# A change to a kernel

A Trainium2 kernel in raw Bass. Each change is traced through the code before it is run; then its result is given, and at the end why.

## The inputs

From the reference program:

~~~python
kernel_name = 'mk_early_fusion_embed_d1_tok_img768_r4_8785c7'
~~~

The reference program's inputs, by name, type and shape:

~~~text
x: float32 [64, 3, 224, 224]
x_txt: int32 [64, 77]
L0_tok_W: float32 [192, 768]
L0_tok_b: float32 [192]
L0_tok_class_token: float32 [192]
L0_tok_pos_emb: float32 [197, 192]
L0_txt_emb: float32 [8000, 192]
L0_txt_Wq: float32 [64, 192]
L0_txt_bq: float32 [192]
L0_txt_Wk: float32 [64, 192]
L0_txt_bk: float32 [192]
L0_txt_Wv: float32 [64, 192]
L0_txt_bv: float32 [192]
L0_txt_Wf: float32 [192, 192]
L0_txt_bf: float32 [192]
L0_txt_g1: float32 [192]
L0_txt_b1: float32 [192]
L0_txt_g2: float32 [192]
L0_txt_b2: float32 [192]
L0_attn_Wq: float32 [192, 256]
L0_attn_Wk: float32 [192, 256]
L0_attn_Wv: float32 [192, 256]
L0_attn_Wo: float32 [256, 192]
L0_attn_Wg: float32 [192, 192]
L0_ffn_ln_w: float32 [192]
L0_ffn_w_router: float32 [192, 16]
L0_ffn_wi: float32 [16, 192, 768]
L0_ffn_wo: float32 [16, 768, 192]
~~~

## The kernel

This version passes the check below. Parts that the changes do not touch are left out, as marked.

~~~python
from contextlib import ExitStack
import numpy as np
import concourse.bass as bass
from concourse import mybir
F32 = mybir.dt.float32
I32 = mybir.dt.int32
BF16 = mybir.dt.bfloat16
ALU = mybir.AluOpType
ACT = mybir.ActivationFunctionType
AX = mybir.AxisListType
ds = bass.ds
BATCH = 64
TXT = 77
IMG = 196
SEQ = 1 + IMG + TXT
D = 192
D0, D1 = 128, 64
# ... lines 18 to 26 left out
FCOL = 4 * TXT
PAIR = 256
IPAIRS = BATCH * IMG // PAIR
IRING = 3
FSTEPS = BATCH // 4
BN_EPS = 1e-5
LN_EPS = 1e-5
C_OFF = (0, 99, 197)
C_LEN = (99, 98, 77)
CH = 99
NC_ = 3
PADT = C_OFF[2] + CH
KD = D // 96
AH, AD = 4, 64
# ... lines 41 to 49 left out
ROW = 2 * D + 4
# ... lines 51 to 54 left out
        self.engine, self.sem, self.base, self.n = engine, sem, 0, 0
# ... lines 56 to 69 left out
    def sb(self, name, shape, dt=F32):
        return self.ctx.enter_context(self.nc.sbuf_tensor(f"{self.prefix}_{name}", shape, dt))
    def ps(self, name, shape, dt=F32):
        return self.ctx.enter_context(self.nc.psum_tensor(f"{self.prefix}_{name}", shape, dt))
    def sem(self, name):
        return self.ctx.enter_context(self.nc.semaphore(f"{self.prefix}_{name}"))
def text_phase(nc, io, h, aff2, ident, image_dram, sems):
    with ExitStack() as ctx:
        S = Scope(nc, ctx, "t")
        S.sem = lambda name: sems.sem(f"t_{name}")
# ... lines 80 to 89 left out
        wf = S.sb("wf", [128, 2, D])
        vecs = S.sb("vecs", [128, 5, 2])
# ... lines 92 to 103 left out
        stats = S.sb("stats", [128, 2, BATCH // 4, 6])
        mv = S.sb("mv", [128, 2, 2])
        var_eps = S.sb("var_eps", [128, 2])
        rstd = S.sb("rstd", [128, 2])
# ... lines 108 to 114 stand in the diff
        ps_s = S.ps("scores", [128, 4, 512])
# ... lines 116 to 121 stand in the diff
        loaded, const_ready = S.sem("loaded"), S.sem("const_ready")
        ids_ready, ids_copied = S.sem("ids_ready"), S.sem("ids_copied")
        gathered = [S.sem("gathered0"), S.sem("gathered1")]
        rows_turned, embedded, cleared = S.sem("rows_turned"), S.sem("embedded"), S.sem("cleared")
        aff1_ready, aff2_ready = S.sem("aff1_ready"), S.sem("aff2_ready")
        var_ready, rstd_ready = S.sem("var_ready"), S.sem("rstd_ready")
        base_low, base_high = S.sem("base_low"), S.sem("base_high")
        staged, projected, q_made, k_made = S.sem("staged"), S.sem("projected"), S.sem("q_made"), S.sem("k_made")
        v_projected, v_made = S.sem("v_projected"), S.sem("v_made")
        scored, topped, lower_done, turned, exp_done = (S.sem("scored"), S.sem("topped"), S.sem("lower_done"), S.sem("turned"),
# ... lines 132 to 134 left out
        t_ready, f_ready, u_made, u_ready = S.sem("t_ready"), S.sem("f_ready"), S.sem("u_made"), S.sem("u_ready")
# ... lines 136 to 138 left out
        image_made, image_copied = S.sem("image_made"), S.sem("image_copied")
        image_out = [S.sem("image_out0"), S.sem("image_out1")]
        PAIRS = BATCH // 2
        def cols(b, n=1):
            return ds(b * TXT, n * TXT)
# ... lines 144 to 152 left out
        def has(b, ahead):
            return not isinstance(b, int) or 0 <= b + ahead < BATCH
# ... lines 155 to 157 left out
        def _(sp):
# ... lines 159 to 170 left out
            sp.dma_start(wf[:], io["Wf"]).then_inc(loaded, 16)
            sp.dma_start(vecs[:], io["vecs"]).then_inc(loaded, 16)
# ... lines 173 to 178 left out
        def _(pool):
# ... lines 180 to 182 left out
            with pool.Fori(0, BATCH // (2 * GATHERS)) as j:
                for par in range(2):
                    b = 2 * GATHERS * j + par * GATHERS
                    pool.wait_ge(rows_turned, b + GATHERS)
                    pool.tensor_copy(ids_now[:, par, :], ids_ok[:, ds(b, GATHERS)]).then_inc(ids_copied, 1)
                    pool.wait_ge(ids_copied, 2 * j + par + 1)
                    pool.sem_inc(passed_pool, 1)
# ... lines 190 to 194 left out
            def stage(b, par):
                pool.tensor_copy(hqk[:, par, :], h[:, 0, cols(b, 2)])
                pool.tensor_copy(hv[0:SLICE, par, :], h[0:D1, 1, cols(b, 2)]).then_inc(staged, 1)
            def turn(b, n, pair, k, quad):
                if k % 2 == 1 and has(b, 3):
                    pool.wait_ge(projected, pair + 1)
                    pool.wait_ge(v_projected, n + 1)
                    carry(pool, passed_pool)
                    stage(b + 3, k // 2)
                if has(b, -2):
                    add(b - 2, n - 2, pair, k % 2)
            def add(b, n, pair, par):
                pool.wait_ge(inverted, n + 1)
                pool.wait_ge(o_out, n + 1)
                carry(pool, passed_pool)
                if par:
                    pool.tensor_tensor(share[0:D1, 2, :], o_sb[0:D1, 2, :], inv[0:D1, 2, :], ALU.mult)
                pool.tensor_tensor(share[:, par, :], o_sb[:, par, :], inv[:, par, :], ALU.mult).then_inc(shared, 1)
                pool.wait_ge(shared, n + 1)
                if par:
                    carry(pool, passed_pool)
                    pool.tensor_tensor(share[0:D1, 3, :], o_sb[D1:128, 2, :], inv[D1:128, 2, :], ALU.mult).then_inc(shifted, 1)
                    pool.wait_ge(shifted, pair)
                carry(pool, passed_pool)
                if par:
                    pool.tensor_tensor(h[0:D1, 1, cols(b - 1)], h[0:D1, 1, cols(b - 1)], share[0:D1, 2, :], ALU.add)
# ... lines 221 to 231 stand in the diff
                    pool.tensor_tensor(rstd[:], var_eps[:], minus_half[:], ALU.pow).then_inc(rstd_ready, 1)
        @block.scalar
        def _(act):
            act.wait_ge(loaded, 16 * LOADS)
            act.wait_ge(cleared, 4)
            for u in range(IPAIRS):
# ... lines 238 to 240 left out
                act.activation(image[:, u % 2, :, :], (ps_q, ps_k)[u % 2][:, 0:2 * D].rearrange("p (a n) -> p a n", a=2),
                               ACT.Copy).then_inc(image_copied, 1)
                act.wait_ge(image_copied, u + 1)
                act.dma_start(image_dram[u * PAIR:(u + 1) * PAIR, :].rearrange("(a p) n -> p a n", p=128),
                              image[:, u % 2, :, :]).then_inc(image_out[u % 2], 16)
            def q_relu(pair, par):
                act.wait_ge(projected, pair + 1)
                for c in range(3):
                    a = act.activation(q_sb[:, par, c, :], ps_q[:, 2 * c * TXT:2 * (c + 1) * TXT], ACT.Relu,
                                       bias=qk_bias[:, 0, c:c + 1], scale=float(D) ** -0.5)
                a.then_inc(q_made, 1)
            def k_relu(pair, par):
                act.wait_ge(projected, pair + 1)
                for c in range(3):
                    a = act.activation(k_sb[:, par, c, :], ps_pt[:, 0, 2 * c * TXT:2 * (c + 1) * TXT], ACT.Relu,
                                       bias=qk_bias[:, 1, c:c + 1])
                a.then_inc(k_made, 1)
# ... lines 258 to 263 left out
            def exp(n, slot):
                act.wait_ge(turned, n + 1)
                act.activation(pt[0:TXT, slot, :, :].rearrange("p (f g) t -> p f (g t)", f=2), ps_pt[0:TXT, :, 0:2 * SC],
                               ACT.Exp).then_inc(exp_done, 1)
            def take_o(n, par):
                act.wait_ge(inverted, n + 1)
                if not isinstance(n, int) or n >= 2:
                    act.wait_ge(added, n - 1)
                act.activation(o_sb[:, par:1 + 2 * par, :], o_ps[:, par:1 + 2 * par, :], ACT.Copy).then_inc(o_out, 1)
            def turn(b, n, pair, k, quad):
                if k % 2 == 0 and has(b, 2):
                    k_relu(pair + 1, 1 - k // 2)
                if k % 2 == 1 and has(b, 0):
                    v_relu(n - 1, (k + 3) % 4)
                if has(b, -3):
                    take_o(n - 3, (k + 1) % 2)
                if k % 2 == 0 and has(b, 2):
                    q_relu(pair + 1, 1 - k // 2)
                if has(b, -1):
                    exp(n - 1, (k + 3) % 4)
# ... lines 284 to 298 stand in the diff
                        act.activation(tb[0:D1, par, 1, :], h[0:D1, 1, ds(q * FCOL, FCOL)], ACT.Identity,
                                       scale=aff1[0:D1, 0, 1:2], bias=aff1[0:D1, 1, 1:2]).then_inc(t_ready, 1)
            for q in range(2):
                act.wait_ge(image_out[q], 16 * ((IPAIRS + 1 - q) // 2))
        @block.tensor
        def _(pe):
            pe.sem_inc(rows_turned, 2 * GATHERS)
            pe.wait_ge(wt_in, 16)
            def turn_rows(b):
# ... lines 308 to 310 left out
                pe.wait_ge(embedded, b + 1)
                pe.transpose(ps_s[:, g % 2, 0:TXT], rows[:, par, g, 0:D0], ident[0:TXT, 0:TXT])
                pe.transpose(ps_s[0:D1, g % 2, TXT:2 * TXT], rows[:, par, g, D0:D], ident[0:TXT, 0:TXT]).then_inc(rows_turned, 1)
            def image_rows(u):
                pe.wait_ge(patches_in[u % IRING], 16 * (u // IRING + 1))
                if u >= 2:
                    pe.wait_ge(image_copied, u - 1)
                for a in range(2):
                    for k in range(KP):
                        mm = pe.matmul((ps_q, ps_k)[u % 2][:, a * D:(a + 1) * D], xk[:, u % IRING, a, k, :], wt[:, k, :],
                                       start=(k == 0), stop=(k == KP - 1))
                mm.then_inc(image_made, 1)
            for u in range(IPAIRS):
                image_rows(u)
                for b in range(max(0, 2 * u - 4), min(2 * u - 2, BATCH)):
                    turn_rows(b)
            pe.wait_ge(loaded, 16 * LOADS)
            pe.wait_ge(cleared, 4)
            def project(pair, par):
                pe.wait_ge(staged, pair + 1)
                for c in range(3):
                    t = slice(2 * c * TXT, 2 * (c + 1) * TXT)
                    pe.matmul(ps_q[:, t], wqk[0:SLICE, c, :], hqk[0:SLICE, par, :], start=True, stop=True)
                    mm = pe.matmul(ps_pt[:, 0, t], wqk[SLICE:128, c, :], hqk[SLICE:128, par, :], start=True, stop=True)
                mm.then_inc(projected, 1)
            def project_v(par):
                for i in range(2):
                    pe.matmul(ps_q[0:TXT, i * D:(i + 1) * D], hv[:, par, i * TXT:(i + 1) * TXT], wv[:],
                              start=True, stop=True).then_inc(v_projected, 1)
            def keep_busy(n):
                for _ in range(n):
                    pe.matmul(ps_pt[:, 1, 0:2 * D], ident[:], wf[:].rearrange("p c d -> p (c d)"), start=True, stop=True)
            def scores(k):
                t = slice((k % 2) * TXT, (k % 2 + 1) * TXT)
                for c in range(3):
                    for r in range(4):
                        g = slice(32 * r, 32 * r + 32)
                        mm = pe.matmul(ps_s[0:TXT, r, c * TXT:(c + 1) * TXT], q_sb[g, k // 2, c, t], k_sb[g, k // 2, c, t],
                                       start=True, stop=True)
                mm.then_inc(scored, 1)
            def turn_scores(par, keys):
                for head in (6, 7, 8, 9, 10, 11, 0, 1, 2, 3, 4, 5):
                    c, r = head // 4, head % 4
                    if head == 0 and keys is not None:
                        pe.wait_ge(k_made, keys)
                    mm = pe.transpose(ps_pt[0:TXT, head // 6, (head % 6) * TXT:(head % 6 + 1) * TXT], lowered[0:TXT, par, r, c, :],
                                      ident[0:TXT, 0:TXT])
                mm.then_inc(turned, 1)
            def mix(k):
# ... lines 360 to 365 left out
                    return mm
                mm = pairs(k % 2, [(k, g) for g in range(4)])
                if k % 2:
# ... lines 369 to 390 stand in the diff
                        pe.wait_ge(lower_done, n)
                    if has(b, -2):
                        pe.wait_ge(exp_done, n - 1)
                    turn_scores((k + 1) % 2, pair + 2 if k % 2 == 0 and has(b, 2) else None)
                if has(b, -2):
                    pe.wait_ge(exp_done, n - 1)
                    if has(b, -3):
                        pe.wait_ge(inverted, n - 2)
                        pe.wait_ge(o_out, n - 2)
                    if k % 2 == 0:
                        pe.wait_ge(v_made, 2 * pair)
                    mix((k + 2) % 4)
                if k % 2 == 0 and has(b, 0):
                    pe.wait_ge(q_made, pair + (2 if has(b, 2) else 1))
                    project_v(k // 2)
            for layer in range(LAYERS):
                pe.wait_ge(aff2_ready, layer + 1)
# ... lines 408 to 421 stand in the diff
            ch.step(dve.memset(one_cols[:], 0.0))
            dve.memset(v_sb[:], 0.0).then_inc(cleared, 1)
            dve.memset(hv[D1:128, :, :], 0.0)
            dve.memset(pt[:], 0.0).then_inc(cleared, 1)
            dve.memset(tb[:], 0.0).then_inc(cleared, 1)
            ch.settle()
# ... lines 428 to 434 stand in the diff
            ch.step(dve.tensor_tensor(ids_wrapped[:], ids[:], ids_low[:], ALU.add))
            ch.settle()
            dve.tensor_scalar(ids_ok[:], ids_wrapped[:], 0.0, float(VOCAB - 1), ALU.max, ALU.min).then_inc(ids_ready, 1)
            dve.tensor_scalar(qk_bias[:, 0, :], qk_bias[:, 0, :], float(D) ** -0.5, None, ALU.mult)
            dve.memset(aff2[:, 0, :], 1.0)
            ch.step(dve.memset(aff2[:, 1, :], 0.0))
            ch.step(dve.memset(mv[:], 1.0))
            ch.settle()
            with dve.Fori(0, BATCH // 2) as j:
                for par in range(2):
                    b = 2 * j + par
                    dve.wait_ge(rows_turned, b + 2 * GATHERS + 1)
                    dve.scalar_tensor_tensor(out=h[:, 0, cols(b)], in0=ps_s[:, par, 0:TXT], scalar=2.0,
                                             in1=pos[:, 0, :], op0=ALU.mult, op1=ALU.add)
                    dve.scalar_tensor_tensor(out=h[0:D1, 1, cols(b)], in0=ps_s[0:D1, par, TXT:2 * TXT], scalar=2.0,
                                             in1=pos[0:D1, 1, :], op0=ALU.mult, op1=ALU.add).then_inc(embedded, 1)
            dve.wait_ge(embedded, BATCH + 2)
            dve.sem_inc(aff2_ready, 1)
            wide = [TXT, 4, 3, TXT]
            def lower(n, par):
# ... lines 455 to 458 left out
                dve.tensor_tensor(lowered[:, par, :, :, :], s, top[:, par, :, :].unsqueeze(3).to_broadcast(wide),
                                  ALU.subtract).then_inc(lower_done, 1)
# ... lines 461 to 465 left out
            def measure(quad, n):
                dve.wait_ge(added, n + 1)
                dve.bn_stats(out=stats[:, 0, ds(quad, 1), :], in_=h[:, 0, cols(4 * quad, 4)])
                dve.bn_stats(out=stats[0:D1, 1, ds(quad, 1), :], in_=h[0:D1, 1, cols(4 * quad, 4)]).then_inc(z_ready, 1)
            def turn(b, n, pair, k, quad):
                if has(b, 0):
                    lower(n, k % 2)
                if has(b, -2):
                    invert(n - 2, k % 2)
                if k == 2 and has(b, -6):
                    measure(quad - 1, n - 3)
            def affine(aff, count, which, n, ready):
                dve.bn_aggr(out=mv[:, 0, :], in_=stats[:, 0, 0:count, :].rearrange("p n s -> p (n s)"))
                ch.step(dve.bn_aggr(out=mv[0:D1, 1, :], in_=stats[0:D1, 1, 0:count, :].rearrange("p n s -> p (n s)")))
# ... lines 480 to 482 left out
                ch.step(dve.tensor_tensor(aff[:, 0, :], vecs[:, which, :], rstd[:], ALU.mult))
                ch.settle()
                ch.step(dve.tensor_tensor(shift[:], mv[:, :, 0], aff[:, 0, :], ALU.mult))
                ch.settle()
# ... lines 487 to 508 stand in the diff
                dve.sem_inc(passed_dve, 1)
                affine(aff2, FSTEPS, 3, 2 * layer + 2, aff2_ready)
            dve.wait_ge(aff2_ready, LAYERS + 1)
def carry(engine, sem):
    engine.sem_inc(sem, 1)
def fusion_phase(nc, io, out, txt, txt_aff, ident, image_dram, rows_dram, table_dram, run, wo_low, wo_high, expert_i, offs_i, sems):
    with ExitStack() as ctx:
        S = Scope(nc, ctx, "f")
        S.sem = lambda name: sems.sem(f"f_{name}")
        image = S.sb("image", [CH, 2, 2, D])
        tx = S.sb("tx", [128, 2, TXT])
        posb = S.sb("pos_bias", [CH, 2, D])
        bias = S.sb("bias", [CH, 2, D])
# ... lines 522 to 551 left out
        xT = S.sb("xT", [128, 2, 2, PADT])
        e_sb = S.sb("e", [128, 4, SEQ])
        r_sb = S.sb("r", [128, 4, SEQ])
        qk = S.sb("qk", [128, 2, 4, PADT])
        va = S.sb("va", [128, 2, NC_, AH, AD + 1])
        th = S.sb("th", [CH, 2, NC_, D])
        at = S.sb("at", [128, AH, PADT])
        kt = S.sb("kt", [CH, 2, DIM])
        st = S.sb("st", [128, 2, 2, AD + 1])
        den, rden = S.sb("den", [CH, 2, 2 * NC_]), S.sb("rden", [CH, 2, 2 * NC_])
        o = S.sb("o", [CH, 2 * NC_, 2, AD])
        oT = S.sb("oT", [128, 2, PADT])
        gated = S.sb("gated", [CH, NC_, D])
        ln2 = S.sb("ln2", [CH, NC_, D])
        rt = S.sb("rt", [CH, 2, NC_, ROW])
        nT = S.sb("nT", [128, 2, PADT])
# ... lines 568 to 571 left out
        first = S.sb("first", [CH, NC_])
# ... lines 573 to 580 left out
        CUM = NC_ * RW
        loaded, made, filled = S.sem("loaded"), S.sem("made"), S.sem("filled")
        image_in = [S.sem("image_in0"), S.sem("image_in1")]
        at_done = [S.sem("at_done0"), S.sem("at_done1")]
# ... lines 585 to 591 stand in the diff
         vg_done, vg_ready, masked, num_done, o_ready, oT_turned, oT_ready, oT_high, y_done, h2_ready,
         var2, rstd2, rms_ready, l_ready, normed, base_ready, nT_turned, nT_ready, lg_done, ex_in, ex_ready,
         rp_ready, hot_ready, cum_done, slots_ready, ob_ready, pool_chain, chain, passed_dve, passed_pool) = (S.sem(n) for n in (
             "h_ready", "text_ready", "var1", "rstd1", "ln1", "xT_turned", "xT_lo", "xT_hi", "qk_done",
             "qk_read", "fm", "vg_done", "vg_ready", "masked", "num_done", "o_ready", "oT_turned", "oT_ready", "oT_high",
             "y_done", "h2_ready", "var2", "rstd2", "rms_ready", "l_ready", "normed", "base_ready", "nT_turned",
# ... lines 598 to 604 stand in the diff
        passed_sp = S.sem("passed_sp")
        block = ctx.enter_context(nc.Block())
        rows_v = rows_dram.rearrange("(b t) n -> b t n", t=SEQ)
# ... lines 608 to 615 stand in the diff
            sp.dma_start(wr[:], io["w_router"]).then_inc(loaded, 16)
            sp.dma_start(lnw[:], io["ln_w"].partition_broadcast(CH)).then_inc(loaded, 16)
            sp.dma_start(mask[:], io["mask"]).then_inc(loaded, 16)
            sp.dma_start(rank[:], io["rank"]).then_inc(loaded, 16)
# ... lines 620 to 631 stand in the diff
                for n in range(NC_):
                    rows = slice(0, C_LEN[n])
                    sp.dma_start(rows_v[ds(b, 1), C_OFF[n]:C_OFF[n] + C_LEN[n], :].rearrange("b t n -> (b t) n"),
                                 rt[rows, q, n, :]).then_inc(rows_out[q], 16)
                    sp.dma_start(out[ds(b, 1), C_OFF[n]:C_OFF[n] + C_LEN[n], :].rearrange("b t n -> (b t) n"),
                                 ob[rows, q, n, :]).then_inc(rows_out[q], 16)
            LAG = 5
# ... lines 639 to 645 stand in the diff
                    sp.dma_start(wo_low[:, e, :, :], io["wo"][:, e, 0:FC // 2, :]).then_inc(wo_in, 16)
                if b % 8 == 1 and 8 < b <= BATCH + 1:
                    e = b // 8 - 1
                    sp.wait_ge(tx_made, b - 1)
                    for e1 in (e, e + EXP // 2):
                        sp.dma_start(wo_high[:, e1, :, :], io["wo"][:, e1, FC // 2:FC, :]).then_inc(wo_in, 16)
            sp.wait_ge(wo_in, 16 * 2 * EXP)
            for q in range(2):
# ... lines 654 to 667 stand in the diff
            pool.memset(none[:], 0.0).then_inc(made, 1)
            pool.iota(tid[:], [[CH, NC_]], base=0, channel_multiplier=1, allow_small_or_imprecise_dtypes=True).then_inc(made, 1)
            pool.wait_ge(made, MADE)
            pool.wait_ge(loaded, 16 * LOADS)
            pool.wait_ge(filled, 16)
            ch = Chain(pool, pool_chain)
            def turn(i, p4, a, b1, b2, c, d):
                p2 = p4 % 2
                if c:
# ... lines 677 to 679 left out
                    ch.step(pool.tensor_tensor(ms1[:], mv2[:, :, 1], rs2[:], ALU.mult))
                    ch.settle()
                    ch.step(pool.tensor_tensor(ms2[:], ms1[:], rs2[:], ALU.mult))
                    ch.settle()
                    carry(pool, passed_pool)
# ... lines 685 to 696 left out
                if c:
                    q = 1 - p2
                    pool.wait_ge(normed, i - 2)
                    pool.tensor_tensor(rt[:, q, :, D:2 * D], h[:, (p4 + 1) % 4, :, :], ln2[:], ALU.add).then_inc(base_ready, 1)
# ... lines 701 to 709 left out
                if c:
# ... lines 711 to 717 left out
                    pool.tensor_tensor(ob[:, q, :, :], ob[:, q, :, :], rt[:, q, :, D:2 * D], ALU.add).then_inc(ob_ready, 1)
            turns(pool, turn)
            for q in range(2):
                pool.wait_ge(slots_out[q], 16 * NC_ * (BATCH // 2))
        @block.scalar
        def _(act):
            act.wait_ge(made, MADE)
            def turn(i, p4, a, b1, b2, c, d):
                p2 = p4 % 2
                if a:
# ... lines 728 to 730 left out
                    act.activation(tx[0:D1, 1, :], txt[0:D1, 1, i * TXT:(i + 1) * TXT], ACT.Identity,
                                   scale=txt_aff[0:D1, 0, 1:2], bias=txt_aff[0:D1, 1, 1:2]).then_inc(tx_made, 1)
                if b1:
                    q = 1 - p2
                    for n in range(4):
# ... lines 736 to 738 left out
                        act.activation(r_sb[:, n, :], B[3 + n][:, 0:SEQ], ACT.Relu).then_inc(qk_read, 1)
# ... lines 740 to 745 left out
                if b2:
                    act.wait_ge(st_done, i - 1)
                    act.activation(st[:], B[0][:, 0:4 * (AD + 1)].rearrange("p (g n e) -> p g n e", g=2, n=2), ACT.Copy).then_inc(st_ready, 1)
                if b1:
                    act.wait_ge(vg_done, 4 * (i - 1) + 1)
                    act.activation(va[0:CH, q, 0:2, :, 0:AD], B[3][0:CH, :].rearrange("p (c h e) -> p c h e", c=2, h=AH), ACT.Copy).then_inc(vg_ready, 1)
                    act.wait_ge(vg_done, 4 * (i - 1) + 2)
                    act.activation(va[0:CH, q, 2, :, 0:AD], B[4][0:CH, 0:DIM].rearrange("p (h e) -> p h e", h=AH), ACT.Copy).then_inc(vg_ready, 1)
                    act.wait_ge(vg_done, 4 * (i - 1) + 3)
                    act.activation(th[:, q, 0:2, :], B[5][0:CH, 0:2 * D].rearrange("p (c n) -> p c n", c=2), ACT.Tanh, scale=0.5).then_inc(vg_ready, 1)
                    act.wait_ge(vg_done, 4 * (i - 1) + 4)
                    act.activation(th[:, q, 2, :], B[6][0:CH, 0:D], ACT.Tanh, scale=0.5).then_inc(vg_ready, 1)
                if c:
                    act.wait_ge(nT_turned, i - 2)
                    act.activation(nT[:, 0, 0:SEQ], B[1][:, 0:SEQ], ACT.Copy)
                    act.activation(nT[0:D1, 1, 0:SEQ], B[2][0:D1, 0:SEQ], ACT.Copy).then_inc(nT_ready, 1)
# ... lines 762 to 768 left out
                if a:
                    act.wait_ge(xT_turned, i + 1)
                    act.activation(xT[0:D1, p2, 1, 0:SEQ], B[6][0:D1, 0:SEQ], ACT.Copy)
                    act.activation(xT[D1:128, p2, 1, 0:SEQ], B[6][0:D1, 0:SEQ], ACT.Copy).then_inc(xT_hi, 1)
                if b2:
                    act.wait_ge(oT_turned, i - 1)
                    act.activation(oT[:, 0, 0:SEQ], B[1][:, 0:SEQ], ACT.Copy).then_inc(oT_ready, 1)
# ... lines 776 to 783 left out
        def _(pe):
            pe.wait_ge(loaded, 16 * LOADS)
            pe.wait_ge(made, MADE)
# ... lines 787 to 845 left out
            def values_gate(m, p2, attended):
                parts = [(0, 0, wv, DIM, 0), (0, DIM, wv, DIM, 1), (1, 0, wv, DIM, 2), (2, 0, wg, D, 0), (2, D, wg, D, 1), (3, 0, wg, D, 2)]
                def part(j, level, rows, start):
# ... lines 849 to 862 left out
                part(1, 1, low, False).then_inc(vg_done, 1)
                part(4, 1, high, False)
                part(2, 1, low, False).then_inc(vg_done, 1)
                part(5, 1, high, False).then_inc(vg_done, 2)
# ... lines 867 to 896 left out
            def turn(i, p4, a, b1, b2, c, d):
# ... lines 898 to 903 left out
                if a:
# ... lines 905 to 908 left out
                    pe.transpose(B[1][0:TXT, D0:D], tx[0:D1, 1, :], ident[0:D1, 0:D1]).then_inc(tx_turned, 1)
# ... lines 910 to 914 left out
                if c:
# ... lines 916 to 918 left out
                    turned(rt[:, q2, :, :], B[1], B[2]).then_inc(nT_turned, 1)
# ... lines 920 to 946 left out
                if b2:
                    pe.wait_ge(oT_ready, i - 1)
                    pe.wait_ge(oT_high, i - 1)
                    for n in range(NC_):
                        bank, col = (B[2], n * D) if n < 2 else (B[1], 0)
                        for k in range(2):
                            mm = pe.matmul(bank[0:CH, col:col + D], oT[:, k, C_OFF[n]:C_OFF[n] + CH], wo[:, k, :],
# ... lines 954 to 961 left out
        @block.vector
        def _(dve):
            ch = Chain(dve, chain)
# ... lines 965 to 970 stand in the diff
            ch.step(dve.tensor_copy(tri[:], mask[:, 0:CH]))
            ch.step(dve.tensor_scalar(run[:], rank[:, 0, :], -float(REGION), float(REGION * EXP - 1), ALU.mult, ALU.add))
            ch.settle()
            ch.step(dve.tensor_scalar(tid[:, 2:3], tid[:, 2:3], float(C_OFF[2] - 2 * CH - 0), None, ALU.add))
            ch.settle()
            ch.step(dve.tensor_scalar(tid[:], tid[:], -float(SEQ), None, ALU.add))
            ch.settle()
            def turn(i, p4, a, b1, b2, c, d):
# ... lines 979 to 981 left out
                def masks():
                    for g in range(2):
                        for r in range(2):
                            dve.wait_ge(at_done[r], 2 * (i - 2) + g + 1)
                        dve.tensor_tensor(at[0:CH, 2 * g:2 * g + 2, 0:SEQ], quad[0:CH, 2 * g:2 * g + 2, 0:SEQ],
                                          mask[:].unsqueeze(1).to_broadcast([CH, 2, SEQ]), ALU.mult).then_inc(masked, 1)
# ... lines 988 to 1015 left out
                if c:
                    dve.wait_ge(l_ready, i - 2)
                    dve.wait_ge(rms_ready, i - 2)
                    if not isinstance(i, int) or i >= 5:
                        dve.wait_ge(rows_out[q2], 48 * (i - 3 - (1 - p2)) if not isinstance(i, int) else 96 * ((i - 3) // 2))
# ... lines 1021 to 1026 left out
                if a:
# ... lines 1028 to 1031 left out
                    dve.wait_ge(image_in[p2], 32 * (i // 2 + 1))
                    dve.tensor_tensor(h[:, p4, 0:2, :], image[:, p2, :, :], posb[:], ALU.add).then_inc(h_ready, 1)
                    dve.wait_ge(h_ready, i + 2)
# ... lines 1035 to 1045 left out
                if d:
# ... lines 1047 to 1061 left out
                    if not isinstance(i, int) or i >= 6:
                        dve.wait_ge(slots_out[p2], 24 * (i - 4 - p2) if not isinstance(i, int) else 48 * ((i - 4) // 2))
                    dve.tensor_tensor(tid_i[:, p2, :], tid[:], none[:], ALU.add)
                    dve.tensor_tensor(slot[:, p2, :], slot0[:], over[:], ALU.add).then_inc(slots_ready, 1)
                if b2:
# ... lines 1067 to 1072 left out
                    dve.tensor_tensor(o[:].rearrange("p j r e -> p r j e"), num[:, :, :, 0:AD],
                                      rden[:].unsqueeze(3).to_broadcast([CH, 2, 2 * NC_, AD]), ALU.mult).then_inc(o_ready, 1)
                if a:
                    dve.wait_ge(xT_turned, i + 1)
                    dve.tensor_copy(xT[:, p2, 0, 0:SEQ], B[5][:, 0:SEQ]).then_inc(xT_lo, 1)
                if b2:
                    dve.wait_ge(oT_turned, i - 1)
                    dve.tensor_copy(oT[:, 1, 0:SEQ], B[2][:, 0:SEQ]).then_inc(oT_high, 1)
                if c:
# ... lines 1082 to 1093 left out
                    dve.tensor_tensor(hot[:], rank[:], first[:].unsqueeze(2).to_broadcast(wide), ALU.is_equal).then_inc(hot_ready, 1)
# ... lines 1095 to 1097 left out
                    dve.reciprocal(rt[:, q2, :, 2 * D:2 * D + 1].rearrange("p c o -> p (c o)"), esum[:]).then_inc(rp_ready, 1)
                if b2:
# ... lines 1100 to 1105 left out
                    dve.scalar_tensor_tensor(out=h[:, (p4 + 2) % 4, :, :], in0=gated[:], scalar=0.5, in1=h[:, (p4 + 2) % 4, :, :],
                                             op0=ALU.mult, op1=ALU.add).then_inc(h2_ready, 1)
# ... lines 1108 to 1134 left out
def moe_phase(nc, io, out, ident, rows_dram, table_dram, wo_low, wo_high, expert_i, offs_i, sems):
    with ExitStack() as ctx:
        S = Scope(nc, ctx, "m")
        S.sem = lambda name: sems.sem(f"m_{name}")
# ... lines 1139 to 1153 left out
        made = S.sem("made")
# ... lines 1155 to 1158 left out
        (x_turned, xa_ready, xr_ready, up_done, hT_lo, hT_hi, y_done, finished, passed_sp, passed_pool) = (S.sem(n) for n in (
# ... lines 1160 to 1164 left out
        def _(sp):
            def load_ids(t, p, before):
# ... lines 1167 to 1170 left out
                sp.dma_start(idt[:, p:p + 1], table_dram[ds(off, TILE), :]).then_inc(ids_in[p], 16)
# ... lines 1172 to 1186 left out
        def _(pool):
            pool.memset(g[:], 0.0).then_inc(made, 1)
            pool.wait_ge(made, 1)
            def gather(t, j, p):
# ... lines 1191 to 1194 left out
                pool.indirect_dma_start(
                    out=g[:, p, :], out_offset=None, in_=rows_dram,
                    in_offset=bass.IndirectOffsetOnAxis(ap=idt[:, p:p + 1], axis=0),
                    bounds_check=BATCH * SEQ - 1, oob_is_err=False).then_inc(rows_in[p], 16)
            def scatter(t, p):
                pool.wait_ge(finished, t + 1)
                carry(pool, passed_pool)
                pool.indirect_dma_start(
                    out=out.rearrange("b t n -> (b t) n"), out_offset=bass.IndirectOffsetOnAxis(ap=idt[:, p:p + 1], axis=0),
                    in_=ob[:, p, :], in_offset=None,
                    bounds_check=BATCH * SEQ - 1, oob_is_err=False).then_inc(rows_out[p], 16)
# ... lines 1206 to 1222 left out
        def _(act):
            def load_up(t, w):
                e = act.value_load(expert_i[0:1, ds(t, 1)], min_val=0, max_val=EXP - 1)
                act.dma_start(wi[:, w, :], io["wi"][ds(e, 1), :, :].rearrange("e p f -> (e p) f")).then_inc(w_in[w], 16)
# ... lines 1227 to 1252 left out
        def _(pe):
            def turn_x(t, j, p):
                pe.wait_ge(rows_in[p], 16 * j + 16)
                pe.transpose(ps_x[0][:, 0:TILE], g[:, p, 0:D0], ident[:])
                pe.transpose(ps_x[1][0:D1, 0:TILE], g[:, p, D0:D], ident[:]).then_inc(x_turned, 1)
# ... lines 1258 to 1299 left out
        def _(dve):
            dve.wait_ge(made, 1)
# ... lines 1302 to 1305 left out
            def x_copy(t):
                dve.wait_ge(x_turned, t + 1)
                dve.tensor_copy(xr[0:D1, :], ps_x[1][0:D1, 0:TILE])
                dve.tensor_copy(xr[D1:128, :], ps_x[1][0:D1, 0:TILE]).then_inc(xr_ready, 1)
            def finish(t, p, before):
# ... lines 1311 to 1313 left out
                dve.scalar_tensor_tensor(out=ob[:, p, :], in0=ps_y[:, 0:D], scalar=g[:, p, 2 * D:2 * D + 1], in1=g[:, p, D:2 * D],
                                         op0=ALU.mult, op1=ALU.add).then_inc(finished, 1)
# ... lines 1316 to 1333 left out
def build(nc, io, out):
    with ExitStack() as ctx:
        S = Scope(nc, ctx, "g")
# ... lines 1337 to 1343 left out
        made = S.sem("made")
        with nc.Block() as block:
            @block.gpsimd
            def _(pool):
                pool.memset(ident[:], 0.0).then_inc(made, 1)
                pool.wait_ge(made, 1)
                pool.affine_select(out=ident[:], in_=ident[:], compare_op=ALU.not_equal, fill=1.0, base=0,
                                   pattern=[[-1, 128]], channel_multiplier=1).then_inc(made, 1)
                pool.wait_ge(made, 2)
# ... lines 1353 to 1360 left out
def layout(inputs):
# ... lines 1362 to 1385 left out
    vecs = np.zeros((128, 5, 2), f)
# ... lines 1387 to 1399 left out
    tb = np.zeros((2 * CH, D), f)
    tb[0] = a["L0_tok_class_token"]
# ... lines 1402 to 1432 left out
~~~

## The check

Each version is built for the chip and then run in the instruction-level simulator with its race detector on. The run must end, and the outputs must be finite and agree with the reference within bounds. A version can fail by a data race, a semaphore race, a deadlock, NaN or inf, wrong values, a read of memory that it has not written, or a refusal by the build. The simulator fills memory that was never written with NaN and refuses most reads of bytes that still belong to an earlier tile.

## Change 1, to the kernel above

~~~diff
--- before.py
+++ after.py
@@ -108,7 +108,7 @@
         minus_half = S.sb("minus_half", [128, 2])
         shift = S.sb("shift", [128, 2])
         aff1 = S.sb("aff1", [128, 2, 2])
-        tb = S.sb("tb", [128, 2, 2, FCOL])
+        tb = S.sb("tb", [128, 4, 2, FCOL])
         wt = S.sb("w_tok", [128, KP, D])
         xk = S.sb("patches", [128, IRING, 2, KP, 128])
         image = S.sb("image", [128, 2, 2, D])
@@ -116,6 +116,7 @@
         ps_pt = S.ps("probsT", [128, 2, 512])
         ps_q = S.ps("q_bank", [128, 512])
         ps_k = S.ps("k_bank", [128, 512])
+        F_PS = [(ps_s[:, 0, :], ps_s[:, 2, :]), (ps_s[:, 1, :], ps_s[:, 3, :]), (ps_pt[:, 0, :], ps_pt[:, 1, :]), (ps_q, ps_k)]
         SC = 3 * TXT
         o_ps = ps_k[:, 0:SC].rearrange("p (s t) -> p s t", s=3)
         d_ps = ps_k[:, SC:2 * SC].rearrange("p (s t) -> p s t", s=3)
@@ -221,11 +222,17 @@
                     pool.tensor_tensor(h[0:D1, 1, cols(b)], h[0:D1, 1, cols(b)], share[0:D1, 3, :], ALU.add)
                 pool.tensor_tensor(h[:, 0, cols(b)], h[:, 0, cols(b)], share[:, par, :], ALU.add).then_inc(added, 1)
             for layer in range(LAYERS):
-                pool.wait_ge(base_low, layer + 1)
-                pool.wait_ge(base_high, layer + 1)
+                if layer:
+                    pool.wait_ge(base_low, 2 * layer - 1)
+                    pool.wait_ge(base_high, 2 * layer - 1)
+                else:
+                    pool.wait_ge(embedded, BATCH + 2)
                 carry(pool, passed_pool)
                 stage(0, 0)
                 stage(2, 1)
+                if layer:
+                    pool.wait_ge(base_low, 2 * layer)
+                    pool.wait_ge(base_high, 2 * layer)
                 turns(pool, layer, turn)
                 for k in range(2):
                     pool.wait_ge(var_ready, 2 * layer + k + 1)
@@ -284,15 +291,19 @@
             for layer in range(LAYERS):
                 n0, pair0 = layer * BATCH, layer * PAIRS
                 act.wait_ge(aff2_ready, layer + 1)
-                act.activation(h[:, 0, :], h[:, 0, :], ACT.Identity, scale=aff2[:, 0, 0:1],
-                               bias=aff2[:, 1, 0:1]).then_inc(base_low, 1)
+                if layer:
+                    act.activation(h[:, 0, cols(0, 4)], h[:, 0, cols(0, 4)], ACT.Identity, scale=aff2[:, 0, 0:1],
+                                   bias=aff2[:, 1, 0:1]).then_inc(base_low, 1)
                 q_relu(pair0, 0)
                 k_relu(pair0, 0)
+                if layer:
+                    act.activation(h[:, 0, cols(4, BATCH - 4)], h[:, 0, cols(4, BATCH - 4)], ACT.Identity, scale=aff2[:, 0, 0:1],
+                                   bias=aff2[:, 1, 0:1]).then_inc(base_low, 1)
                 turns(act, layer, turn)
                 act.wait_ge(aff1_ready, layer + 1)
-                with act.Fori(0, FSTEPS // 2) as j:
-                    for par in range(2):
-                        q = 2 * j + par
+                with act.Fori(0, FSTEPS // 4) as j:
+                    for par in range(4):
+                        q = 4 * j + par
                         act.wait_ge(u_made, layer * FSTEPS + q + 1)
                         act.activation(tb[:, par, 0, :], h[:, 0, ds(q * FCOL, FCOL)], ACT.Identity,
                                        scale=aff1[:, 0, 0:1], bias=aff1[:, 1, 0:1])
@@ -369,22 +380,22 @@
                     mm = pairs(2, [(b4, g) for b4 in (k - 1, k) for g in (4, 5)])
                 mm.then_inc(mixed, 1)
             def turn(b, n, pair, k, quad):
+                if has(b, 0) and not has(b, -1):
+                    pe.wait_ge(q_made, pair + 1)
+                    pe.wait_ge(k_made, pair + 1)
+                    scores(k)
                 if k % 2 == 0 and has(b, 2):
                     if has(b, -2):
                         pe.wait_ge(v_made, 2 * pair)
                         pe.wait_ge(exp_done, n - 1)
-                    else:
-                        pe.wait_ge(q_made, pair + 1)
-                        pe.wait_ge(k_made, pair + 1)
                     project(pair + 1, 1 - k // 2)
                     if not has(b, -1):
                         keep_busy(4)
-                if has(b, 0):
+                if has(b, 0) and has(b, -1):
                     if k % 2 == 0:
                         pe.wait_ge(q_made, pair + 1)
                         pe.wait_ge(k_made, pair + 1)
-                    if has(b, -1):
-                        pe.wait_ge(lower_done, n)
+                    pe.wait_ge(lower_done, n)
                     scores(k)
                 if has(b, -1):
                     if not has(b, 0):
@@ -408,14 +419,15 @@
                 keep_busy(6)
                 project(layer * PAIRS, 0)
                 turns(pe, layer, turn)
-                with pe.Fori(0, FSTEPS // 2) as j:
-                    for par in range(2):
-                        pe.wait_ge(t_ready, layer * FSTEPS + 2 * j + par + 1)
+                with pe.Fori(0, FSTEPS // 4) as j:
+                    for par in range(4):
+                        pe.wait_ge(t_ready, layer * FSTEPS + 4 * j + par + 1)
                         lo, hi = tb[:, par, 0, :], tb[:, par, 1, :]
-                        pe.matmul(ps_s[:, par, 0:FCOL], wf[:, 0, 0:D0], lo, start=True, stop=False)
-                        pe.matmul(ps_s[:, par, 0:FCOL], wf[:, 1, 0:D0], hi, start=False, stop=True)
-                        pe.matmul(ps_s[0:D1, 2 + par, 0:FCOL], wf[:, 0, D0:D], lo, start=True, stop=False)
-                        pe.matmul(ps_s[0:D1, 2 + par, 0:FCOL], wf[:, 1, D0:D], hi, start=False, stop=True).then_inc(f_ready, 1)
+                        first, second = F_PS[par]
+                        pe.matmul(first[:, 0:FCOL], wf[:, 0, 0:D0], lo, start=True, stop=False)
+                        pe.matmul(first[:, 0:FCOL], wf[:, 1, 0:D0], hi, start=False, stop=True)
+                        pe.matmul(second[0:D1, 0:FCOL], wf[:, 0, D0:D], lo, start=True, stop=False)
+                        pe.matmul(second[0:D1, 0:FCOL], wf[:, 1, D0:D], hi, start=False, stop=True).then_inc(f_ready, 1)
         @block.vector
         def _(dve):
             ch = Chain(dve, dve_chain)
@@ -428,7 +440,7 @@
             dve.memset(one_cols[:, 0, 0:HD], 1.0)
             dve.memset(one_cols[:, 1, HD:2 * HD], 1.0).then_inc(cleared, 1)
             dve.sem_inc(embedded, 2)
-            dve.sem_inc(u_made, 2)
+            dve.sem_inc(u_made, 4)
             dve.wait_ge(loaded, 16 * LOADS)
             ch.step(dve.tensor_scalar(ids_low[:], ids[:], 0.0, float(VOCAB), ALU.is_lt, ALU.mult))
             ch.settle()
@@ -487,22 +499,24 @@
                 dve.tensor_tensor(aff[:, 1, :], vecs[:, which + 1, :], shift[:], ALU.subtract).then_inc(ready, 1)
             for layer in range(LAYERS):
                 dve.wait_ge(aff2_ready, layer + 1)
-                dve.tensor_scalar(h[0:D1, 1, :], h[0:D1, 1, :], aff2[0:D1, 0, 1:2], aff2[0:D1, 1, 1:2],
-                                  ALU.mult, ALU.add).then_inc(base_high, 1)
+                if layer:
+                    for part in (cols(0, 4), cols(4, BATCH - 4)):
+                        dve.tensor_scalar(h[0:D1, 1, part], h[0:D1, 1, part], aff2[0:D1, 0, 1:2], aff2[0:D1, 1, 1:2],
+                                          ALU.mult, ALU.add).then_inc(base_high, 1)
                 turns(dve, layer, turn)
                 dve.wait_ge(z_ready, (layer + 1) * (BATCH // 4))
                 dve.sem_inc(passed_dve, 1)
                 affine(aff1, BATCH // 4, 1, 2 * layer + 1, aff1_ready)
-                with dve.Fori(0, FSTEPS // 2) as j:
-                    for par in range(2):
-                        q = 2 * j + par
+                with dve.Fori(0, FSTEPS // 4) as j:
+                    for par in range(4):
+                        q = 4 * j + par
                         dve.wait_ge(f_ready, layer * FSTEPS + q + 1)
-                        dve.scalar_tensor_tensor(out=h[:, 0, ds(q * FCOL, FCOL)], in0=ps_s[:, par, 0:FCOL], scalar=vecs[:, 0, 0:1],
+                        dve.scalar_tensor_tensor(out=h[:, 0, ds(q * FCOL, FCOL)], in0=F_PS[par][0][:, 0:FCOL], scalar=vecs[:, 0, 0:1],
                                                  in1=tb[:, par, 0, :], op0=ALU.add, op1=ALU.add)
-                        dve.scalar_tensor_tensor(out=h[0:D1, 1, ds(q * FCOL, FCOL)], in0=ps_s[0:D1, 2 + par, 0:FCOL],
+                        dve.scalar_tensor_tensor(out=h[0:D1, 1, ds(q * FCOL, FCOL)], in0=F_PS[par][1][0:D1, 0:FCOL],
                                                  scalar=vecs[0:D1, 0, 1:2], in1=tb[0:D1, par, 1, :], op0=ALU.add,
                                                  op1=ALU.add).then_inc(u_made, 1)
-                        dve.wait_ge(u_made, layer * FSTEPS + q + 3)
+                        dve.wait_ge(u_made, layer * FSTEPS + q + 5)
                         dve.bn_stats(out=stats[:, 0, ds(q, 1), :], in_=h[:, 0, ds(q * FCOL, FCOL)])
                         dve.bn_stats(out=stats[0:D1, 1, ds(q, 1), :], in_=h[0:D1, 1, ds(q * FCOL, FCOL)]).then_inc(u_ready, 1)
                 dve.wait_ge(u_ready, (layer + 1) * FSTEPS)
@@ -585,7 +599,7 @@
         kt_turned, kt_ready, st_done, st_ready = S.sem("kt_turned"), S.sem("kt_ready"), S.sem("st_done"), S.sem("st_ready")
         tx_made, tx_turned = S.sem("tx_made"), S.sem("tx_turned")
         nt_ready, ends_done, past_ready, tiles_done = S.sem("nt_ready"), S.sem("ends_done"), S.sem("past_ready"), S.sem("tiles_done")
-        wo_in = S.sem("wo_in")
+        wo_in, image_clear = S.sem("wo_in"), S.sem("image_clear")
         rows_out = [S.sem("rows_out0"), S.sem("rows_out1")]
         slots_out = [S.sem("slots_out0"), S.sem("slots_out1")]
         (h_ready, text_ready, var1, rstd1, ln1, xT_turned, xT_lo, xT_hi, qk_done, qk_read, fm,
@@ -598,7 +612,7 @@
              "nT_ready", "lg_done", "ex_in", "ex_ready", "rp_ready", "hot_ready", "cum_done", "slots_ready", "ob_ready",
              "pool_chain", "chain", "passed_dve", "passed_pool"))
         LOADS = 12
-        MADE = 18
+        MADE = 17
         def turns(engine, turn):
             for i in range(BATCH + 4):
                 turn(i, i % 4, i < BATCH, 1 <= i <= BATCH, 2 <= i <= BATCH + 1, 3 <= i <= BATCH + 2, i >= 4)
@@ -608,8 +622,17 @@
         image_v = image_dram.rearrange("(b c t) n -> b c t n", c=2, t=IMG // 2)
         @block.sync
         def _(sp):
+            def load_image(b, p2):
+                if b >= 2:
+                    sp.wait_ge(h_ready, b)
+                    carry(sp, passed_sp)
+                for n in range(2):
+                    sp.dma_start(image[1 - n:1 - n + IMG // 2, p2, n, :], image_v[ds(b, 1), n, :, :].rearrange("b t n -> (b t) n")).then_inc(image_in[p2], 16)
             sp.dma_start(posb[:], io["pos_emb"]).then_inc(loaded, 16)
             sp.dma_start(bias[:], io["tok_bias"]).then_inc(loaded, 16)
+            sp.wait_ge(image_clear, 1)
+            for b in range(2):
+                load_image(b, b)
             for t, n in ((wq, "a_wq"), (wk, "a_wk"), (wv, "a_wv"), (wg, "a_wg")):
                 sp.dma_start(t[:], io[n]).then_inc(loaded, 16)
             sp.dma_start(wo[:], io["a_wo"].rearrange("(k p) n -> p k n", p=128)).then_inc(loaded, 16)
@@ -620,12 +643,6 @@
             sp.dma_start(tnum[:], io["tnum"].partition_broadcast(EXP)).then_inc(loaded, 16)
             sp.wait_ge(made, MADE)
             sp.dma_start(table_dram.rearrange("(p n) o -> p (n o)", p=128), pad_ids[:]).then_inc(filled, 16)
-            def load_image(b, p2):
-                if not isinstance(b, int) or b >= 2:
-                    sp.wait_ge(h_ready, b)
-                    carry(sp, passed_sp)
-                for n in range(2):
-                    sp.dma_start(image[1 - n:1 - n + IMG // 2, p2, n, :], image_v[ds(b, 1), n, :, :].rearrange("b t n -> (b t) n")).then_inc(image_in[p2], 16)
             def store_rows(b, q):
                 sp.wait_ge(ob_ready, b + 1)
                 carry(sp, passed_sp)
@@ -639,7 +656,7 @@
             for b in range(BATCH + LAG):
                 if b >= LAG:
                     store_rows(b - LAG, (b - LAG) % 2)
-                if b < BATCH:
+                if 2 <= b < BATCH:
                     load_image(b, b % 2)
                 if b % 2 == 0 and 16 <= b < 16 + 2 * EXP:
                     e = b // 2 - 8
@@ -654,14 +671,13 @@
                 sp.wait_ge(rows_out[q], 16 * 6 * (BATCH // 2))
         @block.gpsimd
         def _(pool):
+            pool.memset(image[:], 0.0).then_inc(image_clear, 1)
             pool.memset(pad_ids[:], NO_ROW).then_inc(made, 1)
-            for t in (image,):
-                pool.memset(t[:], 0.0).then_inc(made, 1)
-            for t in (h, th, den):
-                pool.memset(t[:], 1.0).then_inc(made, 1)
-            for t in (xT, qk, oT, nT, rt, at, st):
-                pool.memset(t[:], 0.0).then_inc(made, 1)
-            pool.memset(va[:], 1.0).then_inc(made, 1)
+            pool.memset(h[64:CH, :, 2, :], 1.0).then_inc(made, 1)
+            pool.memset(at[96:128, :, :], 0.0).then_inc(made, 1)
+            for t in (xT[:, :, :, SEQ:PADT], qk[:, :, :, SEQ:PADT], oT[:, :, SEQ:PADT], nT[:, :, SEQ:PADT], nT[64:128, 1, 0:SEQ],
+                      at[0:96, :, SEQ:PADT], rt[:, :, :, 2 * D + 1:ROW]):
+                pool.memset(t, 0.0).then_inc(made, 1)
             pool.memset(minus_half[:], -0.5).then_inc(made, 1)
             pool.memset(ones[:], 1.0).then_inc(made, 1)
             pool.memset(eps[:], LN_EPS).then_inc(made, 1)
@@ -965,6 +981,8 @@
             dve.sem_inc(h_ready, 1)
             dve.sem_inc(fm, 4)
             dve.sem_inc(slots_ready, 1)
+            dve.memset(va[96:128, :, :, :, :], 1.0).then_inc(made, 1)
+            dve.memset(va[0:96, :, :, :, AD:AD + 1], 1.0).then_inc(made, 1)
             dve.wait_ge(loaded, 16 * LOADS)
             dve.wait_ge(made, MADE)
             ch.step(dve.tensor_tensor(posb[:], posb[:], bias[:], ALU.add))
~~~

### Trace

1. The hunks in order.
 - `tb` grows from 2 to 4 slots, 4928 bytes more per partition.
 - `F_PS` names four bank pairs: `ps_s` 0/2, `ps_s` 1/3, `ps_pt` 0/1, `ps_q`/`ps_k`.
 - Pool: in layer 0, the waits on `base_low`/`base_high` become `embedded >= BATCH + 2`. In later layers each wait is split in two.
 - ACT: the layer-0 affine of `h` is dropped. Later layers do it in two parts. The feed-forward loop turns by 4.
 - PE: the first `scores` moves ahead of `project`. The feed-forward writes `F_PS[par]`.
 - DVE: the `u_made` seed is 4 and the wait is `q + 5`. The affine is split and skipped in layer 0. The feed-forward reads `F_PS`.
 - Fusion: new semaphore `image_clear`, `MADE` 17, `load_image` earlier, narrower memsets, two DVE memsets of `va`.

2. `tb` and `u_made`. ACT waits `u_made >= layer*16 + q + 1`. With seed 4, q=0..3 pass at once. q=4 needs 5, so step 0 is finished on DVE, and slot 0 of `tb` and `F_PS[0]` are free. q=15 needs 16, so 12 steps are finished (0..11), and slot 3 was last used by step 11. DVE's own wait after step q is 4 + 16*layer + q + 1, which equals `layer * FSTEPS + q + 5`. In layer 1, q=0 needs 17 = 4 + 13, so step 12 of layer 0 (slot 0) is finished. PE's read of `tb` is covered by `f_ready`, on which DVE waits. FSTEPS is 16, so `FSTEPS // 4` is 4 trips of 4. `dve.memset(tb[:], 0.0)` clears all four slots before `cleared` reaches 4. This closes.

3. Does the feed-forward overwrite attention data in `ps_pt`, `ps_q`, `ps_k`? PE waits `t_ready`. ACT raises that after its own turns and after `aff1_ready`, which DVE raises after its turns and so after the reads of `d_ps`. At the other end, the next layer's `keep_busy(6)` and `project` write `ps_pt` and `ps_q` while DVE may still read F_PS[2] and F_PS[3]. `pe.wait_ge(aff2_ready, layer + 1)` stands before them, and DVE raises it after `u_ready` is full. This closes. `ps_s`(4)+`ps_pt`(2)+`ps_q`+`ps_k` is 8 banks, and 308 fp32 fit one bank.

4. Split affine, layer 1. ACT raises `base_low` to 1 after batches 0..3, and Pool waits 2*1-1 = 1. `stage(0, 0)` and `stage(2, 1)` read batches 0..3. Pool then waits for 2 before its turns touch batch 4 and up. A layer 2 would wait 3, then 4. `base_high` counts the same. `q_relu` between the two ACT parts needs `projected`, which needs `staged`, which needs only the first parts. No cycle.

5. Layer 0 no longer waits for ACT. Is anything lost besides the identity affine (aff2 is 1 and 0)? The removed chain was: ACT finishes its image loop, does the affine, raises `base_low`; Pool waits, stages, raises `staged`; PE's `project` waits `staged`. So `staged` also said that ACT had read the last image banks.
 IPAIRS = 64*196/256 = 49, so u runs 0..48. `(ps_q, ps_k)[u % 2]` puts u=48 in `ps_q`. PE's wait at u=48 is `image_copied >= 47`, which covers ACT's copies u=0..46. The copy of u=48, `act.activation(image[:, u % 2, :, :], (ps_q, ps_k)[u % 2][:, 0:2 * D]...`, reads `ps_q[:, 0:384]`, and no PE wait on it follows.

6. What stands between `image_rows(48)` and `project(0, 0)` on PE? `turn_rows` at u=48 has the range 92..64, which is empty. Then `loaded`, `cleared >= 4`, `aff2_ready >= 1`, `keep_busy(6)`, and `pe.wait_ge(staged, pair + 1)` with pair 0.
 - `loaded` comes from loads and `cleared` from DVE memsets.
 - `aff2_ready` is `dve.sem_inc(aff2_ready, 1)` after `embedded >= 66`. The embedding loop waits only on `rows_turned`, a PE count. The last `turn_rows`, b=63, runs at u=33.
 - `staged` comes from Pool after `embedded >= 66`; its `passed_pool` is raised by Pool itself. So both can be satisfied some fifteen image steps earlier.
 - `keep_busy` writes only `ps_pt[:, 1, 0:384]` and waits for nothing of ACT's.

7. The write is then `pe.matmul(ps_q[:, t], wqk[0:SLICE, c, :], hqk[0:SLICE, par, :], start=True, stop=True)`, with columns 0:154 for c=0, up to 462. It overlaps the columns ACT reads for u=48. ACT's `q_relu` waits `projected`, which orders its later read only. The Trainium skill's PSUM page says two engines on one bank and quadrant at once collide without arbitration, and that software must guard the bank. Six short matmuls may delay the write past the copy, but duration is not an order, and ACT's backlog (`image_out` DMA starts, copies 47 and 48) is not bounded by them. Pool's few omitted lines around its gathers could hold a wait on ACT, but none is printed. The finding is an unordered PE write against an ACT read of `ps_q`.

8. PE turn in layer 0, b=0. `scores(0)` now comes first, after `q_made` and `k_made` reach pair+1, and writes `ps_s`. DVE's embedding reads of `ps_s` ended before `aff2_ready`. `project(pair + 1, 1)` then overwrites `ps_q` and `ps_pt` after those same waits, so ACT's relus have read them. For b=1 both engines keep `lower_done >= n`. For the tail, `has(b, 0)` is false and nothing changes. Closes.

9. Fusion counts. Before: 1+1+3+7+1 = 13, plus `minus_half`, `ones`, `eps`, `none`, `tid` = 18. After: pad, `h`, `at` (3), seven slices (10), the same five (15), two DVE memsets (17). This equals `MADE`, and the printed waiters ask for the full total. Starts at partitions 0, 64 and 96 raise no question.

10. Fusion coverage. `image` is cleared before `sp.wait_ge(image_clear, 1)`, so rows 0 and 98 stay zero. `h` chunk 2 rows 77..98 lie inside `h[64:CH, :, 2, :]`. `va` rows 96..98 are memset and then overwritten by ACT after `made`. The `AD` column is set on all rows. `xT`, `qk`, `oT`, `nT` pads 274:296 are zeroed, and `nT[64:128, 1]` too. `st` is written whole by ACT, and `th` on all 99 rows. `den` lost its fill and its writers are omitted, so it stays undecided. `load_image` at b=0,1 needs no `h_ready`, and from b=2 the waits are as before.

11. Ranking. The `ps_q` conflict between ACT's copy of u=48 and PE's first `project` is met first, at the start of layer 0, and no printed wait orders the two. The `tb` and `F_PS` rotation closes by `u_made`, the reuse across layers by `aff2_ready`, and the fusion counts by 17. The forecast is that the race detector reports the `ps_q` accesses. The remaining doubt is an unprinted wait.

Verdict before the run: it fails with a data race (chance of passing: 14 in 100).

### Result

The version failed with a data race.

~~~text
PsumBankConflict: PSUM bank conflict (core 0): Activation READ(t_q_bank) and the earlier PE WRITE(t_q_bank) both use PSUM bank 6, partitions 0-31, and nothing orders them: the earlier instruction is PE instruction #725 and engine Activation is only synchronized with PE instructions through #716.
Prior Instruction I-2398 :  PE Matmult out=[dt.float32@t_q_bank_set+154:[[512, 128], [1, 154]]] in=[dt.float32@t_hqk_set:[[308, 64], [1, 154]], dt.float32@t_wqk_set+128:[[384, 64], [1, 128]]] start_tensor_calc=True stop_tensor_calc=True tile_size=(64, 128) tile_position=(0, 0) 
Current Instruction I-1004 : ACT Activation wait:S[g_t_image_out0]>=384 out=[dt.float32@t_image_set:[[768, 128], [1, 384]]] in=[dt.float32@t_q_bank_set:[[512, 128], [1, 384]], 0, 1, 0] func=ActivationFunctionType.Copy  update:S[g_t_image_copied]++1
~~~

## Trying a fix

Steps 5 to 7 found this. The wait `image_out0>=384`, 16 * 24, marks ACT's copy of u=48; I-2398 is `project`'s c=1 write at column 154 of `q_bank`. PE must wait for all `IPAIRS` copies before its first `project`, after `keep_busy`, which touches neither image bank.

~~~diff
--- before.py
+++ after.py
@@ -418,4 +418,5 @@
                 pe.wait_ge(aff2_ready, layer + 1)
                 keep_busy(6)
+                pe.wait_ge(image_copied, IPAIRS)
                 project(layer * PAIRS, 0)
                 turns(pe, layer, turn)
~~~

The count 49 is reached only after ACT's last copies from both `ps_q` and `ps_k`, so every later PE write there is ordered. ACT's image loop needs nothing from `project`, so no cycle arises, and in later layers the wait already holds. No space is added. The remaining risk is a second fault behind this one, chiefly the narrowed fusion fills: `den` and `st` lost theirs, and the writers of `den` are left out. Chance of passing: 84 in 100.

The patched version failed with a data race.

~~~text
RaceCondition: Serialization hazard (Pool instruction with Q7 core 4 writing SBUF partitions 64-79 then Pool instruction with Q7 core 0 writing SBUF partitions 64-79): the earlier instruction is Pool instruction #735 and engine Pool is only synchronized with Pool instructions through #733 when the current instruction issues; two Q7 cores both reading, or both writing, the same 16 SBUF partitions at the same time can corrupt data and hang the Pool engine (seen on trn2 hardware). Make the Pool engine wait for the earlier instruction's completion before it issues the current one.
Earlier instruction:
I-5547 :  PL Memset out=[dt.int32@f_pad_ids_set:[[513, 128], [1, 513]]] mode=Const constant=1048576  update:S[g_f_made]++1
Current instruction:
I-5548 :  PL Memset out=[dt.float32@f_h_set+147840:[[2304, 35], [576, 4], [1, 192]]] mode=Const constant=1065353216  update:S[g_f_made]++1
~~~

### A second try, on top of the first

The `q_bank` fault is gone; another that it hid now shows. The Q7 cores are counted from the operand's start partition, sixteen to a core. I-5547, the `pad_ids` fill from partition 0, gives 64-79 to core 4. I-5548, `h[64:CH, :, 2, :]`, starts at 64 and gives them to core 0. `made` is raised between them but not waited for: Pool is synchronized through #733, the earlier fill is #735. The change's narrowed fills set this off; `at[96:128, :, :]` and `nT[64:128, 1, 0:SEQ]` repeat the slip. A repair needs one core split or a wait at each change of start. A count of `made` does not single out Pool's fills, since DVE raises it too. DVE has no Q7 cores, so moving these three there keeps them narrow.

~~~diff
--- before.py
+++ after.py
@@ -675,7 +675,5 @@
             pool.memset(image[:], 0.0).then_inc(image_clear, 1)
             pool.memset(pad_ids[:], NO_ROW).then_inc(made, 1)
-            pool.memset(h[64:CH, :, 2, :], 1.0).then_inc(made, 1)
-            pool.memset(at[96:128, :, :], 0.0).then_inc(made, 1)
-            for t in (xT[:, :, :, SEQ:PADT], qk[:, :, :, SEQ:PADT], oT[:, :, SEQ:PADT], nT[:, :, SEQ:PADT], nT[64:128, 1, 0:SEQ],
+            for t in (xT[:, :, :, SEQ:PADT], qk[:, :, :, SEQ:PADT], oT[:, :, SEQ:PADT], nT[:, :, SEQ:PADT],
                       at[0:96, :, SEQ:PADT], rt[:, :, :, 2 * D + 1:ROW]):
                 pool.memset(t, 0.0).then_inc(made, 1)
@@ -983,4 +981,7 @@
             dve.sem_inc(fm, 4)
             dve.sem_inc(slots_ready, 1)
+            dve.memset(h[64:CH, :, 2, :], 1.0).then_inc(made, 1)
+            dve.memset(at[96:128, :, :], 0.0).then_inc(made, 1)
+            dve.memset(nT[64:128, 1, 0:SEQ], 0.0).then_inc(made, 1)
             dve.memset(va[96:128, :, :, :, :], 1.0).then_inc(made, 1)
             dve.memset(va[0:96, :, :, :, AD:AD + 1], 1.0).then_inc(made, 1)
~~~

Every printed Pool fill left in the fusion setup starts at partition 0, so each core keeps its partitions. `made` still totals 17, now 12 from Pool and 5 from DVE, and its printed waiters ask for all of it. The moved regions are disjoint from Pool's, and no engine waits in a circle. The remaining risk is an unwritten read further on, since `den`, `st` and `th` lost their fills and the writers of `den` are left out. Chance of passing: 80 in 100.

The patched version passed the check.

The run confirms that the two patches together pass; the patched version was not run on a chip. Both cure their faults. The wait on `image_copied` gives up the overlap of the first `project` with ACT's last copies; it could also stand after `pe.wait_ge(cleared, 4)`. Moving three fills to DVE keeps them narrow; waits on a Pool-only semaphore would serve too. The run does not test each moved fill alone.

## Why change 1 failed

Before the change Pool waited for `base_low`, which ACT raised after all its image copies, and only then staged; `staged` thus protected the last bank that PE reuses. The rule is in the message and on the Trainium skill's PSUM page: two engines in one bank and quadrant need a semaphore. A chip could be harmed too: if ACT lags, the accesses collide (status 1004, wrong data), or the image rows are overwritten before the copy. Whether the timing occurs on a chip was not run.

The runs showed a second fault. Two Pool instructions that both read or both write the same 16 SBUF partitions on different Q7 cores need a wait for the first one's completion between them, even where they touch different tiles. The second message states it, and the Trainium skill's GPSIMD page says that consecutive Pool instructions are not a barrier between cores. Before the change these fills covered whole tiles from partition 0, so each core kept its own partitions.

The trace in hindsight. The forecast of the first failure was right; steps 5 to 7 decided it. Step 7 allowed for a wait in Pool's omitted lines; the message shows no ordering.

Step 9 is wrong in "Starts at partitions 0, 64 and 96 raise no question": on Pool those starts change which core has a partition, and that was the second fault.

Step 8 goes beyond the printed code in "both engines keep `lower_done >= n`": the printed wait is PE's alone, `pe.wait_ge(lower_done, n)`.

The other counts hold on recount: 4928 bytes for `tb`, `u_made` 17 = 4 + 13, `MADE` 18 and 17. Step 10 left `den` open because its writers are omitted; the patched version also has no fill of it, so the simulator accepts that. The four-slot `tb` and `F_PS` rotation stands in the patched version too.

To carry over. When a wait is dropped, here because the arithmetic behind it is an identity, check which other accesses that wait also ordered, such as the readers of reused PSUM banks in the last trips of the preceding loop, which no later trip waits for. When a Pool compute instruction is made to start at another partition, check which Q7 cores the instructions around it gave those partitions to, and wait for the earlier one's completion where the cores differ.
